# A change to a kernel

A Trainium2 kernel in raw Bass. Each change is traced through the code before it is run; then its result is given, and at the end why.

## The inputs

From the reference program:

~~~python
kernel_name = 'mk_seq_postln_d1_jaxref_r8_6c5482'
~~~

The reference program's inputs, by name, type and shape:

~~~text
L0_attn_x: float32 [32, 256, 128]
L0_attn_W_attn: float32 [384, 128]
L0_attn_W_proj: float32 [128, 128]
L0_attn_lora_attn_A: float32 [128, 64]
L0_attn_lora_attn_B: float32 [64, 384]
L0_attn_lora_proj_A: float32 [128, 64]
L0_attn_lora_proj_B: float32 [64, 128]
L0_attn_bn_gamma: float32 [384]
L0_attn_bn_beta: float32 [384]
L0_ffn_router_ln_scale: float32 [128]
L0_ffn_router_ln_bias: float32 [128]
L0_ffn_router_w: float32 [8, 128]
L0_ffn_router_b: float32 [8]
L0_ffn_expert_ln_scale: float32 [8, 128]
L0_ffn_expert_ln_bias: float32 [8, 128]
L0_ffn_w1: float32 [8, 512, 128]
L0_ffn_b1: float32 [8, 512]
L0_ffn_w2: float32 [8, 128, 512]
L0_ffn_b2: float32 [8, 128]
~~~

## The kernel

This version passes the check below. Parts that the changes do not touch are left out, as marked.

~~~python
import math
from contextlib import ExitStack
import concourse.bass as bass
from concourse import mybir
F32 = mybir.dt.float32
BF16 = mybir.dt.bfloat16
F16 = mybir.dt.float16
I32 = mybir.dt.int32
U32 = mybir.dt.uint32
ALU = mybir.AluOpType
ACT = mybir.ActivationFunctionType
AXX = mybir.AxisListType.X
P = 128
# ... lines 14 to 16 left out
EPS_FFN = 1e-6
class Progress:
    def __init__(self, eng, sem):
        self.eng, self.sem, self.base, self.n = eng, sem, 0, 0
    def did(self, ins):
        ins.then_inc(self.sem, 1)
        self.n += 1
    def settle(self, at=None):
        self.eng.wait_ge(self.sem, self.base + (self.n if at is None else at))
def wait(eng, sem, value):
    if isinstance(value, int) and value <= 0:
        return
    eng.wait_ge(sem, value)
def run_steps(eng, step, total, unroll, front, back, progress=None, per_loop=0):
# ... lines 31 to 33 left out
    if loops:
# ... lines 35 to 41 left out
                assert progress.n - start == per_loop, (progress.n - start, per_loop)
        if progress:
# ... lines 44 to 54 stand in the diff
    TPB = T // P
    CAP = NTOK + P
# ... lines 57 to 60 left out
    NPART = E + 1
# ... lines 62 to 64 left out
    DATA, FIRST, TOK, MEAN, ROOT, ROOT0 = E, E + P, E + P + 1, E + P + 2, E + P + 3, E + P + 4
    XW = ROOT0 + 1
    VW = E + P
# ... lines 68 to 70 left out
    with ExitStack() as ctx:
        def sb(name, shape, dt=F32):
            return ctx.enter_context(nc.sbuf_tensor(name, shape, dt))
        def sem(name):
            return ctx.enter_context(nc.semaphore(name))
        bank = [ctx.enter_context(nc.psum_tensor(f"bank{i}", [P, 512], F32)) for i in range(8)]
        xT = sb("xT", [P, NTOK])
        x_all = sb("x_all", [P, NT, XW])
        w1T = sb("w1T", [P, E, H])
        w2T = sb("w2T", [P, E, HC, P])
# ... lines 81 to 83 left out
        def carver(region):
            used = [0]
            def carve(shape):
                n, at = 1, used[0]
# ... lines 88 to 96 left out
        ident = sb("ident", [P, P])
        ident_b = sb("ident_b", [P, P], BF16)
        mask_b = sb("mask_b", [P, 2 * P], BF16)
        before = sb("before", [P, P], F16)
        not_before = sb("not_before", [P, P], F16)
        ones_h = sb("ones_h", [P, P], F16)
        ones = sb("ones", [P, P])
        ones_b = sb("ones_b", [P, P], BF16)
        zeros = sb("zeros", [P, P])
        inv_c = sb("inv_c", [1, P])
# ... lines 107 to 131 stand in the diff
        scr3 = sb("scr3", [P, 3, P])
        bn = sb("bn", [P, 5, 3])
# ... lines 134 to 136 left out
        s_cov, s_proj, s_var, s_rstd, s_qk, s_m, s_vw, s_mt, s_cv = [sem(n) for n in (
            "s_cov", "s_proj", "s_var", "s_rstd", "s_qk", "s_m", "s_vw", "s_mt", "s_cv")]
        wpmT = sb("wpmT", [P, P])
        wp2 = sb("wp2", [P, P])
# ... lines 141 to 144 left out
        wvvT = sb("wvvT", [P, E + VW])
        cv = sb("cv", [P, VW])
        cv3 = sb("cv3", [P, TPB * (E + VW)], BF16)
# ... lines 148 to 172 stand in the diff
        nmax, rsum = sb("nmax", [P, 2, TPB]), sb("rsum", [P, U, TPB])
        rinv = sb("rinv", [P, 2, TPB])
# ... lines 175 to 187 left out
        (s_z, s_v, s_zs, s_vs, s_sc, s_mx, s_p, s_pt, s_pts, s_y, s_oh, s_rk, s_pos, s_mv6, s_ln, s_rr, s_ge,
         s_yr) = [sem(n) for n in (
            "s_z", "s_v", "s_zs", "s_vs", "s_sc", "s_mx", "s_p", "s_pt", "s_pts", "s_y", "s_oh", "s_rk",
            "s_pos", "s_mv6", "s_ln", "s_rr", "s_ge", "s_yr")]
        s_scat = [sem(f"s_scat{i}") for i in range(ROWS)]
        n0_h = sb("n0_h", [P, E], F16)
        n0 = sb("n0", [P, E])
        base = sb("base", [P, 2, NPART])
# ... lines 196 to 221 left out
        LATE_GE = 2
        s_padd = [sem("s_padd0"), sem("s_padd1")]
        XR, YR = 4, 16
# ... lines 225 to 244 left out
        s_comb, s_mv, s_pw, s_sh, s_os, s_out = [sem(n) for n in ("s_comb", "s_mv", "s_pw", "s_sh", "s_os", "s_out")]
        s_scaled, s_first = sem("s_scaled"), sem("s_first")
        s_yb = [sem(f"s_yb{i}") for i in range(U)]
        s_own_dve, s_own_pool = sem("s_own_dve"), sem("s_own_pool")
        def own_wait(eng, s_own):
            eng.sem_inc(s_own, 1)
        out_v = out.rearrange("b (j p) c -> b p j c", p=P)
        y_v = ybuf[0:2 * NTOK, :].rearrange("(b t p k) c -> b p t (k c)", t=TPB, p=P, k=2)
        zero_col = sb("zero_col", [P, 1])
        def x_row(b, t):
            return x_all[:, b * TPB + t, DATA:DATA + P]
        def x_cols(b, t, first, end):
            return x_all[:, b * TPB + t, first:end]
        def of_batch(b):
            return slice(b * TPB, (b + 1) * TPB)
# ... lines 260 to 275 stand in the diff
                sp.dma_start(queue[DUMMY:DUMMY + E * P, :].rearrange("(a p) c -> p a c", p=P),
                             pad_rows[:, g * E:(g + 1) * E, :]).then_inc(s_zero, 16)
            def pad(g, e):
                end = sp.value_load(ends_i[0:1, g, e:e + 1], min_val=e * CAP, max_val=e * CAP + NTOK)
                sp.dma_start(queues[g][bass.ds(end, P), :], pad_rows[:, g * E + e, :]).then_inc(s_padd[g], 16)
            def group_ready(g, n_batch):
                for q in range(ROWS):
                    sp.wait_ge(s_scat[q], SCAT * len(range(q, n_batch, ROWS)))
                sp.wait_ge(s_padd[g], 16 * E)
            def load_rows(j, slot, queue):
                wait(sp, s_gt, j - XR + 1)
                wait(sp, s_ix, j - XR + 1)
                row = sp.value_load(tab_row[0:1, bass.ds(j, 1)], min_val=0, max_val=DUMMY + (E - 1) * P)
                sp.dma_start(xg[:, slot], queue[bass.ds(row, P), :]).then_inc(s_xg[slot], 16)
            sp.wait_ge(s_pad, 1)
            sp.wait_ge(s_pad2, 1)
# ... lines 292 to 294 left out
            sp.wait_ge(s_tab, 1)
            sp.wait_ge(s_sc, NB)
# ... lines 297 to 310 left out
            def results_written(n_tiles):
                for q in range(YR):
                    sp.wait_ge(s_yo[q], 16 * len(range(q, n_tiles, YR)))
            group_ready(1, NB)
            sp.wait_ge(s_tab, 2)
# ... lines 316 to 335 left out
                store(n)
            sp.wait_ge(s_out, 16 * NB)
# ... lines 338 to 343 stand in the diff
            pg.did(pool.memset(ones_h[:], 1.0))
# ... lines 345 to 352 stand in the diff
            pg.did(pool.iota(iota_e[:], [[1, E]], base=0, channel_multiplier=0, allow_small_or_imprecise_dtypes=True))
            pg.did(pool.iota(g_iota[:], [[1, NPART]], base=1, channel_multiplier=0,
                             allow_small_or_imprecise_dtypes=True))
            for g in range(2):
                pg.did(pool.iota(look[:, g, 1, 0:E], [[1, E]], base=0, channel_multiplier=0,
# ... lines 358 to 372 left out
            pg.did(pool.affine_select(out=ident[:], in_=ones[:], pattern=[[-1, P]], compare_op=ALU.is_equal,
                                      fill=0.0, base=0, channel_multiplier=1))
            pg.did(pool.affine_select(out=ident_b[:], in_=ones_b[:], pattern=[[-1, P]], compare_op=ALU.is_equal,
# ... lines 376 to 381 stand in the diff
                                      fill=0.0, base=0, channel_multiplier=1))
            pg.settle()
            pool.sem_inc(s_const, 1)
            pg.did(pool.memset(pad_rows[:, :, 0:P], 0.0))
            pg.did(pool.memset(pad_rows[:, :, P:P + 1], -1.0))
# ... lines 387 to 390 left out
            pool.sem_inc(s_rows, 1)
# ... lines 392 to 394 left out
            pg.did(pool.iota(pad_rows[:, :, P + 1:P + 2], [[P, 2 * E], [0, 1]], base=2 * NTOK + 2 * E * P,
                             channel_multiplier=1, allow_small_or_imprecise_dtypes=True))
            pg.settle()
            pool.sem_inc(s_pad2, 1)
            def scatter(b):
                pool.wait_ge(s_pos, b + 1)
                own_wait(pool, s_own_pool)
                for t in range(TPB):
                    for c in range(2):
                        pool.indirect_dma_start(
                            out=queues[b >= NB0], out_offset=bass.IndirectOffsetOnAxis(pos_i[:, b, t, c:c + 1], 0),
                            in_=x_all[:, b * TPB + t, DATA:DATA + W], in_offset=None).then_inc(s_scat[b % ROWS], 16)
# ... lines 407 to 418 left out
            def add_scaled(n):
# ... lines 420 to 422 left out
                pool.tensor_tensor(rows, rows, yb[:, n % U, :, 0, :], ALU.add).then_inc(s_comb, 1)
            BETWEEN = 6
            for j in range(NTILE0):
# ... lines 426 to 428 left out
                if j == 24:
                    last = slice((NB - LATE_GE) * TPB, NT)
                    pool.wait_ge(s_gd, 1)
                    pool.tensor_tensor(ge[:, last], e_col[:, 0:LATE_GE * TPB], gd[:, last], ALU.pow).then_inc(s_gel, 1)
# ... lines 433 to 445 left out
            root(NB - 1)
        s_fold_pe, s_fold_dve = sem("s_fold_pe"), sem("s_fold_dve")
# ... lines 448 to 500 stand in the diff
                              stop=(r == NT - 1))
# ... lines 502 to 525 stand in the diff
            mm(tally, ones_h[:], base_h[:].rearrange("p t e -> p (t e)"), start=True, stop=False,
               skip_group_check=True)
            def rank_rest(s):
                for t in range(TPB):
# ... lines 530 to 535 stand in the diff
                wait(pe, s_vs, b)
                mm(bank[1][:, 0:TPB * (E + VW)], ones_b[:], cv3[:], start=True, stop=False)
            def start_scores(b):
                wait(pe, s_p, b - 1)
                mm(bank[2 + b % 2][:, 0:2 * P], ident_b[:], mask_b[:], start=True, stop=False)
            def make_v(b):
                for t in range(TPB):
                    last = mm(bank[1][:, t * (E + VW):(t + 1) * (E + VW)], xT[:, b * T + t * P:b * T + (t + 1) * P],
                              wvvT[:], start=False, stop=(t == TPB - 1))
                last.then_inc(s_v, 1)
            def scores(b, s):
# ... lines 547 to 549 left out
                mm(sc[:, 0:P], zT[:, s, 0:P], x0, start=False, stop=False)
                mm(sc[:, P:2 * P], zT[:, s, P:T], x1, start=False, stop=True)
                mm(sc[:, 2 * P:3 * P], zT[:, s, P:T], x0, start=True, stop=True).then_inc(s_sc, 1)
            def attend_step(k, q, use, known):
# ... lines 554 to 565 stand in the diff
                if has[-1]:
                    make_z(k + 1)
                    start_v(k + 1)
                    start_scores(k + 1)
                if has[4]:
                    b, s = k - 4, k % 2
                    pe.wait_ge(s_oh, b + 1)
                    wait(pe, s_pos, b)
# ... lines 574 to 577 left out
                    add(1, before, m_sum[:, s, 1, :], start=False, stop=False).then_inc(s_rk, 1)
                if has[-1]:
                    make_v(k + 1)
                if has[1]:
# ... lines 582 to 587 stand in the diff
                if has[-1]:
                    scores(k + 1, (q + 1) % 2)
                if has[1]:
# ... lines 591 to 593 left out
                    wait(pe, s_yr, b)
                    v0, v1 = vs[:, (q - 1) % U, 0, :], vs[:, (q - 1) % U, 1, :]
# ... lines 596 to 607 stand in the diff
                    spread_table(0)
            def spread_table(g):
                pe.wait_ge(s_tabp, g + 1)
                for kind in range(2):
                    mm(bank[6][0:1, kind * P:(kind + 1) * P], tab_p[:, g, kind:kind + 1], ident[:], start=True,
                       stop=True)
                mm(bank[6][:, 2 * P:3 * P], ones[:], tab_d[:, g, :], start=True, stop=True).then_inc(s_tabt, 1)
# ... lines 615 to 620 stand in the diff
                if known is None or known < NTILE:
                    pe.wait_ge(s_xn, k + 1)
                    wait(pe, s_gts, k - 1)
                    tr(bank[q % 2][:, 0:P], xg[:, q % XR, 0:P], ident[:]).then_inc(s_gt, 1)
                if known is None or 0 <= known - 1 < NTILE:
# ... lines 626 to 628 left out
                    wait(pe, s_hs, j - 1)
                    for h in range(HC):
                        last = mm(bank[2 + s][:, h * P:(h + 1) * P], w1c[:, (q - 1) % XR, h * P:(h + 1) * P],
                                  xgT[:, s, :], start=True, stop=True)
                    last.then_inc(s_h, 1)
                if known is None or 0 <= known - 2 < NTILE:
                    j, s = k - 2, q % 2
                    pe.wait_ge(s_hs, j + 1)
                    wait(pe, s_ys, j - 1)
                    if known == 3:
                        pe.wait_ge(s_yr, NB)
                    for h in range(HC):
                        last = mm(bank[4 + s][:, 0:P], hs[:, s, h, :],
                                  w2T[:, bass.ds(e, 1), h, :].rearrange("p a d -> p (a d)"),
                                  start=(h == 0), stop=(h == HC - 1))
                    last.then_inc(s_yy, 1)
# ... lines 645 to 655 left out
                ffn_step(k, k % (2 * XR), k // (2 * XR), k)
        @block.scalar
# ... lines 658 to 690 stand in the diff
                wait(act, s_sc, b - 1)
                cp(zT[:, b % 2, :], bank[0][:, 0:T], bias=u_z[:]).then_inc(s_zs, 1)
            def copy_v(b):
                act.wait_ge(s_v, b + 1)
                wait(act, s_y, b - U + 1)
                from_x = bank[1][:, 0:2 * (E + VW)].rearrange("p (t c) -> p t c", t=TPB)
                cp(x_all[:, of_batch(b), 0:E], from_x[:, :, 0:E])
                cp(vs[:, b % U], from_x[:, :, E:E + VW]).then_inc(s_vs, 1)
            def roots(b):
# ... lines 700 to 703 left out
                act.activation(lnv[:, s, :, 0], var, ACT.Ln, bias=eps_1[:],
                               scale=1.0 + EPS_FFN).then_inc(s_ln, 1)
                act.wait_ge(s_ln, b + 1)
                act.activation(x_all[:, of_batch(b), ROOT:ROOT0 + 1], lnv[:, s], ACT.Exp, scale=-0.5).then_inc(s_rr, 1)
            def attend_step(k, q, use, known):
# ... lines 709 to 715 stand in the diff
                    copy_v(k + 1)
                if has[1]:
                    b, s = k - 1, (k - 1) % 2
# ... lines 719 to 728 stand in the diff
                    wait(act, s_pt, b - 1)
                    wait(act, s_yr, b - U + 1)
                    act.activation(pr[:, s, 0, :], bank[2 + s][:, 0:P], ACT.Exp, bias=nmax[:, s, 0:1],
                                   accum_out=rsum[:, b % U, 0:1])
                    act.activation(pr[:, s, 1:3, :].rearrange("p t c -> p (t c)"), bank[2 + s][:, P:3 * P], ACT.Exp,
                                   bias=nmax[:, s, 1:2], accum_out=rsum[:, b % U, 1:2]).then_inc(s_p, 1)
# ... lines 735 to 742 left out
            def fetch_w1(k, q):
                e = act.value_load(tab_e[0:1, bass.ds(k, 1)], min_val=0, max_val=E - 1)
                wait(act, s_h, k - XR + 1)
                cp(w1c[:, q % XR, :], w1T[:, bass.ds(e, 1), :].rearrange("p a h -> p (a h)"),
                   bias=zero_col[:]).then_inc(s_w1s, 1)
            def ffn_step(k, q, use, known):
                if known is None or known < NTILE:
                    act.wait_ge(s_gt, k + 1)
                    wait(act, s_h, k - 1)
                    cp(xgT[:, q % 2, :], bank[q % 2][:, 0:P], bias=one_col[:]).then_inc(s_gts, 1)
# ... lines 753 to 759 left out
            def norm(n):
                act.wait_ge(s_sh, n + 1)
                for t in range(TPB):
                    row = x_all[:, n * TPB + t, DATA:DATA + P]
                    last = act.activation(row, row, ACT.Identity, bias=sh7[:, n % U, t:t + 1],
                                          scale=r7[:, n % U, t:t + 1])
                last.then_inc(s_os, 1)
            def scale_second(n):
                act.wait_ge(s_yb[n % U], (n // U) * 16 + 16)
                for t in range(TPB):
                    row = yb[:, n % U, t, 0, :]
                    last = act.activation(row, row, ACT.Identity, bias=zero_col[:],
                                          scale=gates[:, n * TPB + t, 1:2])
# ... lines 773 to 801 left out
        def _(v):
            pg = Progress(v, s_dve)
# ... lines 804 to 855 stand in the diff
                op(v.tensor_tensor_reduce(scr3[:, g, :], pj[:, g, 0:P], wn[:, g, :], 1.0, EPS_BN, ALU.mult, ALU.add,
                                          bn[:, MSQ, g:g + 1]))
            op(v.tensor_copy(bn[:, MEAN_Y, :], pj[:, :, P]))
            pg.settle()
# ... lines 860 to 867 stand in the diff
            op(v.scalar_tensor_tensor(out=s01[:], in0=bn[:, SCALE, 0:1], scalar=float(C) ** -0.5, in1=bn[:, SCALE, 1:2],
                                      op0=ALU.mult, op1=ALU.mult))
            op(v.tensor_tensor(bn[:, SQ, :], bn[:, MEAN_Y, :], bn[:, SCALE, :], ALU.mult))
# ... lines 871 to 877 left out
            v.sem_inc(s_qk, 1)
# ... lines 879 to 881 left out
            v.sem_inc(s_qk, 1)
# ... lines 883 to 886 left out
            v.sem_inc(s_mt, 1)
            v.wait_ge(s_vw, 1)
# ... lines 889 to 895 stand in the diff
                                 cvp[32 * n:32 * n + 1, n, :].unsqueeze(1).to_broadcast([1, TPB, VW])))
# ... lines 897 to 905 stand in the diff
                if known == COUNT0:
                    pg.settle()
                    with nc.allow_low_precision(reason="whole numbers up to 2 * NT"):
                        v.tensor_reduce(n0_h[:], oh_all[:, 0:NB0 * TPB].rearrange("p t k e -> p e (t k)"),
                                        AXX, ALU.add).then_inc(s_n0, 1)
                b2, s2, b3, s3, b4 = k - 2, k % 2, k - 3, (k - 3) % 2, k - 4
# ... lines 912 to 933 left out
                if has[2]:
                    v.wait_ge(s_y, b2 + 1)
                    pg.settle()
                    for t in range(TPB):
                        last = v.scalar_tensor_tensor(
# ... lines 939 to 961 left out
                if has[2]:
                    pg.settle(made_st)
                    for t in range(TPB):
                        last = v.bn_aggr(x_cols(b2, t, MEAN, MEAN + 2), st6[:, t, :])
# ... lines 966 to 981 left out
                if has[4]:
                    pg.settle(made_ohr)
                    with nc.allow_low_precision(reason="whole numbers below 2**24"):
                        v.tensor_reduce(pos_i[:, b4], ohr[:], AXX, ALU.add).then_inc(s_pos, 1)
# ... lines 986 to 989 left out
                    op(v.reciprocal(rinv[:, (k - 1) % 2, :], rsum[:, (k - 1) % U, :]))
                if has[3]:
# ... lines 992 to 999 stand in the diff
                                   ALU.logical_shift_right))
                pg.settle()
                v.sem_inc(s_pad, 1)
# ... lines 1003 to 1025 left out
            def take_table(g):
                here = slice(g * NTILE0, g * NTILE0 + N_TILES[g])
# ... lines 1028 to 1132 left out
            def combine_late(n):
                if n < NB:
                    v.wait_ge(s_yb[n % U], (n // U) * 16 + 16)
                    for ins in add_rows(n, 1):
                        last = ins
# ... lines 1138 to 1160 left out
NAMES = ("x", "W_attn", "W_proj", "lora_attn_A", "lora_attn_B", "lora_proj_A", "lora_proj_B", "bn_gamma", "bn_beta")
FFN_NAMES = ("router_ln_scale", "router_ln_bias", "router_w", "router_b", "expert_ln_scale", "expert_ln_bias",
             "w1", "b1", "w2", "b2")
def kernel(**inputs):
    import numpy as np
# ... lines 1166 to 1175 stand in the diff
    build(nc, *args, out)
    r = run_bass_kernel_spmd(nc, [arrays], core_ids=[0])
    return r.results[0]["out"]
~~~

## The check

Each version is built for the chip and then run in the instruction-level simulator with its race detector on. The run must end, and the outputs must be finite and agree with the reference within bounds. A version can fail by a data race, a semaphore race, a deadlock, NaN or inf, wrong values, a read of memory that it has not written, or a refusal by the build. The simulator fills memory that was never written with NaN and refuses most reads of bytes that still belong to an earlier tile.

## Change 1, to the kernel above

~~~diff
--- before.py
+++ after.py
@@ -44,11 +44,10 @@
             progress.base, progress.n = 0, start + loops * per_loop
     for k in range(front + loops * unroll, total):
         step(k, k % unroll, k // unroll, k)
-def build(nc, x, w_attn, w_proj, la_a, la_b, lp_a, lp_b, gamma, beta, r_ls, r_lb, r_w, r_b,
-          e_ls, e_lb, w1, b1, w2, b2, out):
+def build(nc, x, x_t, wide, low, r_b, w1_t, b1_rows, w2_t, b2, out):
     NB, T, C = x.shape
-    E, H, _ = w1.shape
-    R = la_a.shape[1]
+    _, E, H = w1_t.shape
+    R = low.shape[0]
     HC = H // P
     NTOK = NB * T
     NT = NTOK // P
@@ -107,25 +106,31 @@
         iota_e = sb("iota_e", [P, E])
         part = sb("part", [P, 1])
         one_col = sb("one_col", [P, 1])
-        s_const = sem("s_const")
-        s_mat, s_par, s_go = sem("s_mat"), sem("s_par"), sem("s_go")
-        N_MAT, N_PARAM = 6, 6
+        N_SMALL, N_WARM = 3, 7
+        s_const, s_b1f, s_wr = sem("s_const"), sem("s_b1f"), sem("s_wr")
+        s_small, s_go = sem("s_small"), sem("s_go")
         s_dve, s_pool = sem("s_dve"), sem("s_pool")
         CH = 4
         NCH = NT // CH
         pad_rows = sb("pad_rows", [P, 2 * E, W])
         s_x = [sem(f"s_x{c}") for c in range(NCH)]
-        s_one, s_tr, s_ev, s_gram = sem("s_one"), sem("s_tr"), sem("s_ev"), sem("s_gram")
+        s_xt = [sem(f"s_xt{c}") for c in range(NCH)]
+        s_one, s_gram, s_warm = sem("s_one"), sem("s_gram"), sem("s_warm")
         x_chunks = x.rearrange("b t c -> (b t) c").rearrange("(n j p) c -> n p j c", j=CH, p=P)
-        wa = sb("wa", [P, 3, P])
-        wp = sb("wp", [P, P])
-        aA, aB = sb("aA", [P, R]), sb("aB", [R, 3 * P])
-        pA, pB = sb("pA", [P, R]), sb("pB", [R, P])
-        gb = sb("gb", [P, 2, 3])
-        rls, rlb = sb("rls", [P, 1]), sb("rlb", [P, 1])
-        rwT, rb = sb("rwT", [P, E]), sb("rb", [1, E])
-        aAT, pAT = sb("aAT", [R, P]), sb("pAT", [R, P])
-        wm = sb("wm", [P, 3, P])
+        wide_s, low_s = sb("wide_s", wide.shape), sb("low_s", low.shape)
+        def taker(tile):
+            at = [0]
+            def take(n):
+                at[0] += n
+                return tile[:, at[0] - n:at[0]]
+            return take
+        take = taker(wide_s)
+        waT, wp, wpT, rwT, lsT, ldT = take(3 * P), take(P), take(P), take(E), take(E), take(E)
+        gb = take(6).rearrange("p (n a) -> p n a", n=2)
+        rls, rlb = take(1), take(1)
+        take = taker(low_s)
+        aB, aAT, pB, pAT = take(3 * P), take(P), take(P), take(P)
+        rb = sb("rb", [1, E])
         wmT = sb("wmT", [P, 3 * P])
         wn = sb("wn", [P, 3, P])
         cov = sb("cov", [P, P + 1])
@@ -148,25 +153,19 @@
         cvp = sb("cvp", [P, 3, VW], BF16)
         rls_bc, rlb_bc = sb("rls_bc", [P, P]), sb("rlb_bc", [P, P])
         r_bias = sb("r_bias", [P, E])
-        w_rows = sb("w_rows", [P, 2 * E * H])
-        w2n = w_rows[:, 0:E * H].rearrange("p (e h) -> p e h", e=E)
-        w1n = w_rows[:, E * H:2 * E * H].rearrange("p (e k d) -> p e k d", e=E, k=HC)
-        EARLY_X = 12
-        FOLD_STEP, X_STEP = 1, 3
-        W_STEP = X_STEP + NCH - EARLY_X
-        W1_FIRST = 2
-        W_ORDER = [("w1", e) for e in range(W1_FIRST)] + [("w2", e) for e in range(E)] + [
-            ("w1", e) for e in range(W1_FIRST, E)]
-        def chunk_bank(c):
-            return (0, 1, 6)[c % 3] if c < 9 else (1, 6, 1)[c - 9] if c < EARLY_X else 6
-        def chunk_after(c):
-            return max([n + 1 for n in range(c) if chunk_bank(n) == chunk_bank(c)], default=0)
-        b1c = sb("b1c", [P, E * HC])
-        ls_bc, ld_bc = sb("ls_bc", [P, E * P]), sb("ld_bc", [P, E * P])
-        w1s = sb("w1s", [P, HC, P])
-        w1k = sb("w1k", [P, HC])
+        w1r = sb("w1r", [P, E, H])
+        dl = sb("dl", [P, E])
+        fold_l = sb("fold_l", [P, E, P])
+        b1f = sb("b1f", [P, H])
+        b1p = sb("b1p", [P, H], BF16)
+        b1s = sb("b1s", [P, H], BF16)
+        own = sb("own", [P, E])
+        pick_b = sb("pick_b", [P, E, P], BF16)
+        W1_FIRST = 3
+        def fold_bank(e):
+            return bank[(6, 4, 5)[e] if e < W1_FIRST else 6]
         s_w1 = [sem(f"s_w1_{e}") for e in range(E)]
-        s_w2, s_ls, s_w1p, s_wt, s_wc = [sem(n) for n in ("s_w2", "s_ls", "s_w1p", "s_wt", "s_wc")]
+        s_w2, s_wt, s_wc, s_dl, s_fl, s_b1s = [sem(n) for n in ("s_w2", "s_wt", "s_wc", "s_dl", "s_fl", "s_b1s")]
         U = 4
         zT = sb("zT", [P, 2, T])
         vs = sb("vs", [P, U, TPB, VW])
@@ -260,16 +259,22 @@
         block = ctx.enter_context(nc.Block())
         @block.sync
         def _(sp):
-            def load_w1(e):
-                sp.dma_start(w1n[:, e], w1[e].rearrange("(p k) d -> p k d", k=HC)).then_inc(s_w1[e], 16)
             def load_chunk(c):
                 sp.dma_start(x_all[:, c * CH:(c + 1) * CH, DATA:DATA + P], x_chunks[c]).then_inc(s_x[c], 16)
-            for c in range(NCH):
+            def load_columns(c):
+                here = slice(c * CH * P, (c + 1) * CH * P)
+                sp.dma_start(xT[:, here], x_t[:, here]).then_inc(s_xt[c], 16)
+            for c in range(0, NCH, 2):
                 load_chunk(c)
+            load_columns(0)
             for e in range(E):
-                load_w1(e)
+                sp.dma_start(w1r[:, e], w1_t[:, e]).then_inc(s_w1[e], 16)
+                if e >= W1_FIRST:
+                    load_columns(e - W1_FIRST + 1)
+            for c in range(E - W1_FIRST + 1, NCH):
+                load_columns(c)
             for e in range(E):
-                sp.dma_start(w2n[:, e, :], w2[e]).then_inc(s_w2, 16)
+                sp.dma_start(w2T[:, e], w2_t[:, e]).then_inc(s_w2, 16)
             sp.dma_start(b2_bc[:], b2.rearrange("e d -> (e d)").partition_broadcast(P)).then_inc(s_go, 16)
             sp.wait_ge(s_rows, 1)
             for g, queue in enumerate(queues):
@@ -338,6 +343,7 @@
         @block.gpsimd
         def _(pool):
             pg = Progress(pool, s_pool)
+            pool.memset(pick_b[:, 0, :], 0.0).then_inc(s_warm, 1)
             pool.memset(x_all[:, :, FIRST:FIRST + 1], 1.0).then_inc(s_one, 1)
             pg.did(pool.memset(ones[:], 1.0))
             pg.did(pool.memset(ones_b[:], 1.0))
@@ -345,8 +351,7 @@
             pg.did(pool.memset(cv3[:], 0.0))
             pg.did(pool.iota(base_h[:], [[0, TPB], [CAP // P, E]], base=0, channel_multiplier=0,
                              allow_small_or_imprecise_dtypes=True))
-            pg.did(pool.memset(zeros[:], 0.0))
-            pg.did(pool.memset(inv_c[:], 1.0 / C))
+            pg.did(pool.memset(own[:], 0.0))
             pg.did(pool.memset(one_col[:], 1.0))
             pg.did(pool.memset(zero_col[:], 0.0))
             pg.did(pool.memset(mask_b[:], 0.0))
@@ -376,6 +381,10 @@
                                       fill=0.0, base=0, channel_multiplier=1))
             pg.did(pool.affine_select(out=mask_b[:], in_=mask_b[:], pattern=[[0, 2], [-1, P]], compare_op=ALU.is_ge,
                                       fill=MASKED, base=0, channel_multiplier=1))
+            for n in range(3):
+                pg.did(pool.affine_select(out=own[:], in_=own[:], pattern=[[-1, E]], compare_op=ALU.not_equal,
+                                          fill=1.0 / C, base=-32 * n, channel_multiplier=1))
+                pg.settle()
             pg.did(pool.affine_select(out=before[:], in_=ones_h[:], pattern=[[1, P]], compare_op=ALU.is_gt,
                                       fill=0.0, base=0, channel_multiplier=-1))
             pg.did(pool.affine_select(out=not_before[:], in_=ones_h[:], pattern=[[-1, P]], compare_op=ALU.is_ge,
@@ -448,53 +457,40 @@
         @block.tensor
         def _(pe):
             mm, tr = pe.matmul, pe.transpose
-            pe.wait_ge(s_one, 1)
             gram = bank[7][:, 0:P + 1]
+            pe.wait_ge(s_warm, 1)
+            for n in range(N_WARM):
+                mm(bank[6][:, 0:P], pick_b[:, 0, :], pick_b[:, 0, :], start=True, stop=True)
             def fold_round(r):
                 wait(pe, s_fold_dve, r)
                 if r == 0:
+                    pe.wait_ge(s_small, 16 * N_SMALL)
+                    for a in range(3):
+                        mm(bank[4][:, a * P:(a + 1) * P], aB[:, a * P:(a + 1) * P], aAT, start=True, stop=True)
+                    last = mm(bank[2][:, 0:P], pB, pAT, start=True, stop=True)
+                else:
                     pe.wait_ge(s_const, 1)
-                    pe.wait_ge(s_mat, 16 * N_MAT)
-                    tr(bank[5][0:R, 0:P], aA[:], ident[:])
-                    last = tr(bank[5][0:R, P:2 * P], pA[:], ident[:])
-                elif r == 1:
-                    mm(bank[3][:, 0:3 * P], aAT[:], aB[:], start=True, stop=True)
-                    mm(bank[2][:, 0:P], wp[:], ident[:], start=True, stop=False)
-                    last = mm(bank[2][:, 0:P], pB[:], pAT[:], start=False, stop=True)
-                elif r == 2:
-                    for a in range(3):
-                        tr(bank[4][:, a * P:(a + 1) * P], wm[:, a, :], ident[:])
-                    mm(bank[2][:, P:2 * P], wp[:], wpmT[:], start=True, stop=True)
-                    last = mm(bank[2][:, 2 * P:3 * P], wpmT[:], wp[:], start=True, stop=True)
-                else:
-                    mm(bank[2][:, 3 * P:3 * P + E], rls_bc[:], rwT[:], start=True, stop=True)
-                    mm(bank[2][:, 3 * P + E:3 * P + 2 * E], rlb_bc[:], rwT[:], start=True, stop=False)
+                    mm(bank[2][:, P:2 * P], wp, wpmT[:], start=True, stop=True)
+                    mm(bank[2][:, 2 * P:3 * P], wpmT[:], wp, start=True, stop=True)
+                    mm(bank[2][:, 3 * P:3 * P + E], rls_bc[:], rwT, start=True, stop=True)
+                    mm(bank[2][:, 3 * P + E:3 * P + 2 * E], rlb_bc[:], rwT, start=True, stop=False)
                     mm(bank[2][:, 3 * P + E:3 * P + 2 * E], ones[0:1, :], rb[:], start=False, stop=True)
                     for g in range(3):
                         last = tr(bank[5][:, g * P:(g + 1) * P], wmT[:, g * P:(g + 1) * P], ident[:])
                 last.then_inc(s_fold_pe, 1)
-            ROUND_AFTER_CHUNK = {4: 0, 6: 1, 9: 2, 12: 3}
-            def transpose_chunk(c):
-                wait(pe, s_ev, chunk_after(c))
-                for t in range(CH):
-                    last = tr(bank[chunk_bank(c)][:, t * P:(t + 1) * P], x_all[:, c * CH + t, DATA:DATA + P], ident[:])
-                last.then_inc(s_tr, 1)
-            def transpose_weights(n):
-                kind, e = W_ORDER[n]
-                if n == 0:
-                    pe.wait_ge(s_ev, NCH)
-                wait(pe, s_wc, n)
-                if kind == "w1":
-                    pe.wait_ge(s_w1p, e + 1)
-                else:
-                    pe.wait_ge(s_w2, 16 * E)
-                by_part = w2n[:, e, :].rearrange("d (p k) -> d k p", k=HC)
-                for h in range(HC):
-                    last = tr(bank[6][:, h * P:(h + 1) * P], w1n[:, e, h, :] if kind == "w1" else by_part[:, h, :],
-                              ident[:])
-                last.then_inc(s_wt, 1)
+            ROUND_AFTER_CHUNK = {4: 0, 8: 1}
+            def fold_w1(e):
+                pe.wait_ge(s_w1[e], 16)
+                if e == 0:
+                    pe.wait_ge(s_fl, 1)
+                    pe.wait_ge(s_b1s, 1)
+                wait(pe, s_wc, e if e > W1_FIRST else e - W1_FIRST + 1)
+                mm(fold_bank(e)[:], fold_l[:, e, :], w1r[:, e], start=True, stop=False)
+                mm(fold_bank(e)[:], pick_b[:, e, :], b1s[:], start=False, stop=True).then_inc(s_wt, 1)
             for c in range(NCH):
                 pe.wait_ge(s_x[c], 16)
+                if c == 0:
+                    pe.wait_ge(s_one, 1)
                 for t in range(CH):
                     r = c * CH + t
                     last = mm(gram, x_all[:, r, DATA:DATA + P], x_all[:, r, DATA:DATA + P + 1], start=(r == 0),
@@ -502,24 +498,20 @@
                 if c in ROUND_AFTER_CHUNK:
                     fold_round(ROUND_AFTER_CHUNK[c])
             last.then_inc(s_gram, 1)
-            for c in range(2):
-                transpose_chunk(c)
             pe.wait_ge(s_cov, 1)
-            mm(bank[2][:, 3 * P + 2 * E:3 * P + 3 * E], wp2[:], wvvT[:, 0:E], start=True, stop=True)
             for g in range(3):
                 last = mm(bank[3][:, g * (P + 1):(g + 1) * (P + 1)], wmT[:, g * P:(g + 1) * P], cov[:], start=True,
                           stop=True)
             last.then_inc(s_proj, 1)
-            for c in range(2, 9):
-                transpose_chunk(c)
+            mm(bank[2][:, 3 * P + 2 * E:3 * P + 3 * E], wp2[:], wvvT[:, 0:E], start=True, stop=True).then_inc(s_wr, 1)
+            for e in range(W1_FIRST):
+                fold_w1(e)
             pe.wait_ge(s_qk, 1)
             mm(bank[2][:, 0:P], wn[:, 0, :], wn[:, 1, :], start=True, stop=True)
             mm(bank[2][:, P:P + 1], wn[:, 1, :], t01[:], start=True, stop=True).then_inc(s_m, 1)
             pe.wait_ge(s_qk, 2)
             mm(bank[3][:, 0:VW], wn[:, 2, :], wp2T[:], start=True, stop=True)
             mm(bank[3][:, VW:2 * VW], tv_bc[:], wp2T[:], start=True, stop=True).then_inc(s_vw, 1)
-            for c in range(9, EARLY_X - 1):
-                transpose_chunk(c)
             tally = bank[7][:, 0:TPB * E]
             def add(t, weights, m, **kw):
                 return mm(bank[7][:, t * E:(t + 1) * E], weights[:], m, skip_group_check=True, **kw)
@@ -530,6 +522,8 @@
                     add(t, not_before, m_sum[:, s, t, :], start=False, stop=False)
                 return add(0, ones_h, m_sum[:, s, 1, :], start=False, stop=False)
             def make_z(b):
+                if b % (CH // TPB) == 0:
+                    pe.wait_ge(s_xt[b * TPB // CH], 16)
                 wait(pe, s_zs, b)
                 mm(bank[0][:, 0:T], MT[:], xT[:, b * T:(b + 1) * T], start=True, stop=True).then_inc(s_z, 1)
             def start_v(b):
@@ -554,12 +548,9 @@
                 has = {d: known is None or 0 <= known - d < NB for d in (-1, 1, 4)}
                 if known == 0:
                     pe.wait_ge(s_mt, 1)
-                    pe.wait_ge(s_ev, chunk_after(9))
                     make_z(0)
-                    transpose_chunk(EARLY_X - 1)
                     start_scores(0)
                     scores(0, 0)
-                    pe.wait_ge(s_ev, EARLY_X)
                     pe.wait_ge(s_cv, 1)
                     start_v(0)
                     make_v(0)
@@ -582,6 +573,8 @@
                     b, s = k - 1, (q - 1) % 2
                     pe.wait_ge(s_p, b + 1)
                     wait(pe, s_pts, b)
+                    if known == 1:
+                        pe.wait_ge(s_wc, W1_FIRST)
                     for n in range(3):
                         last = tr(bank[4][:, n * P:(n + 1) * P], pr[:, s, n, :], ident[:])
                     last.then_inc(s_pt, 1)
@@ -596,12 +589,10 @@
                     mm(bank[5][:, 0:VW], prT[:, s, 0, :], v0, start=True, stop=True)
                     mm(bank[5][:, VW:2 * VW], prT[:, s, 2, :], v0, start=True, stop=False)
                     mm(bank[5][:, VW:2 * VW], prT[:, s, 1, :], v1, start=False, stop=True).then_inc(s_y, 1)
-                if X_STEP <= k < W_STEP:
-                    transpose_chunk(EARLY_X + k - X_STEP)
-                elif W_STEP <= k < W_STEP + 2 * E:
-                    transpose_weights(k - W_STEP)
+                if k + W1_FIRST < E:
+                    fold_w1(k + W1_FIRST)
                 if known == COUNT0:
-                    pe.wait_ge(s_wc, 2 * E)
+                    pe.wait_ge(s_wc, E)
                     pe.wait_ge(s_n0, 1)
                     mm(bank[6][:, 3 * P:3 * P + E], ones_h[:], n0_h[:], start=True, stop=True).then_inc(s_n0t, 1)
                 if known == COUNT0 + 2:
@@ -615,6 +606,7 @@
             run_steps(pe, attend_step, NB + 2, U, NB + 2, 0)
             pe.wait_ge(s_vs, NB)
             pe.wait_ge(s_tab, 1)
+            pe.wait_ge(s_w2, 16 * E)
             def ffn_step(k, q, use, known):
                 if known is None or known >= 2:
                     e = pe.value_load(tab_e[0:1, bass.ds(k - 2, 1)], min_val=0, max_val=E - 1)
@@ -658,33 +650,25 @@
         def _(act):
             def cp(out_, in_, bias=0.0):
                 return act.activation(out_, in_, ACT.Identity, bias=bias)
+            act.dma_start(low_s[:], low).then_inc(s_small, 16)
+            act.dma_start(wide_s[:], wide).then_inc(s_small, 16)
+            act.dma_start(rb[:], r_b.unsqueeze(0)).then_inc(s_small, 16)
             act.preload_act_table_set("natural_log_exp_and_others")
-            for dst, src in ((aA[:], la_a), (pA[:], lp_a), (aB[:], la_b), (pB[:], lp_b), (wp[:], w_proj),
-                             (wa[:], w_attn.rearrange("(i a) c -> i a c", a=3))):
-                act.dma_start(dst, src).then_inc(s_mat, 16)
-            with nc.allow_non_contiguous_dma(reason="small parameters, transposed"):
-                for dst, src in ((rls[:], r_ls.unsqueeze(1)), (rlb[:], r_lb.unsqueeze(1)),
-                                 (rb[:], r_b.unsqueeze(0)), (rwT[:], r_w.rearrange("e d -> d e")),
-                                 (gb[:, 0, :], gamma.rearrange("(a p) -> p a", p=P)),
-                                 (gb[:, 1, :], beta.rearrange("(a p) -> p a", p=P))):
-                    act.dma_start(dst, src).then_inc(s_par, 16)
-                act.wait_ge(s_x[11], 16)
-                act.dma_start(b1c[:].rearrange("p (e k) -> p e k", e=E),
-                              b1.rearrange("e (p k) -> p e k", k=HC)).then_inc(s_ls, 16)
-            for dst, src in ((ls_bc[:], e_ls), (ld_bc[:], e_lb)):
-                act.dma_start(dst, src.rearrange("e d -> (e d)").partition_broadcast(P)).then_inc(s_ls, 16)
+            for c in range(1, NCH, 2):
+                act.dma_start(x_all[:, c * CH:(c + 1) * CH, DATA:DATA + P], x_chunks[c]).then_inc(s_x[c], 16)
+                if c == 3:
+                    act.dma_start(b1f[:], b1_rows).then_inc(s_b1f, 16)
             act.wait_ge(s_const, 1)
-            def copy_chunk(c):
-                act.wait_ge(s_tr, c + 1)
-                cp(xT[:, c * (CH * P):(c + 1) * (CH * P)], bank[chunk_bank(c)][:], bias=zero_col[:]).then_inc(s_ev, 1)
-            def copy_weights(n):
-                act.wait_ge(s_wt, n + 1)
-                kind, e = W_ORDER[n]
-                dst = w1T[:, e, :] if kind == "w1" else w2T[:, e].rearrange("p h d -> p (h d)")
-                last = cp(dst, bank[6][:], bias=zero_col[:])
-                last.then_inc(s_wc, 1)
-            for c in range(EARLY_X - 1):
-                copy_chunk(c)
+            act.wait_ge(s_dl, 1)
+            for e in range(E):
+                last = act.activation(fold_l[:, e, :], ident[:], ACT.Identity, bias=dl[:, e:e + 1],
+                                      scale=lsT[:, e:e + 1])
+            last.then_inc(s_fl, 1)
+            def copy_w1(e):
+                act.wait_ge(s_wt, e + 1)
+                cp(w1T[:, e, :], fold_bank(e)[:], bias=zero_col[:]).then_inc(s_wc, 1)
+            for e in range(W1_FIRST):
+                copy_w1(e)
             act.wait_ge(s_mt, 1)
             def copy_z(b):
                 act.wait_ge(s_z, b + 1)
@@ -709,7 +693,6 @@
                 has = {d: 0 <= k - d < NB for d in (-1, 0, 1, 2, 4)}
                 if k == 0:
                     copy_z(0)
-                    copy_chunk(EARLY_X - 1)
                     copy_v(0)
                 if has[-1]:
                     copy_z(k + 1)
@@ -719,10 +702,8 @@
                     act.wait_ge(s_pt, b + 1)
                     wait(act, s_y, b - 1)
                     cp(prT[:, s].rearrange("p t c -> p (t c)"), bank[4][:, 0:3 * P]).then_inc(s_pts, 1)
-                if X_STEP < k <= W_STEP:
-                    copy_chunk(EARLY_X + k - 1 - X_STEP)
-                elif W_STEP < k <= W_STEP + 2 * E:
-                    copy_weights(k - 1 - W_STEP)
+                if 0 < k <= E - W1_FIRST:
+                    copy_w1(k - 1 + W1_FIRST)
                 if has[0]:
                     b, s = k, k % 2
                     act.wait_ge(s_mx, b + 1)
@@ -804,52 +785,49 @@
             def op(ins):
                 pg.did(ins)
             v.wait_ge(s_const, 1)
-            def of_expert(bc, e):
-                return bc[:, e * P:(e + 1) * P].unsqueeze(1).to_broadcast([P, HC, P])
-            def fold_expert(e, part):
-                w = w1n[:, e]
-                if part == 0:
-                    v.wait_ge(s_w1[e], 16)
-                    for k in range(HC):
-                        op(v.tensor_tensor_reduce(w1s[:, k, :], w[:, k, :], ld_bc[:, e * P:(e + 1) * P], 1.0 / C,
-                                                  b1c[:, e * HC + k:e * HC + k + 1], ALU.mult, ALU.add,
-                                                  w1k[:, k:k + 1]))
-                elif part == 1:
-                    op(v.tensor_tensor(w, w, of_expert(ls_bc, e), ALU.mult))
-                    pg.settle()
-                else:
-                    v.tensor_tensor(w, w, w1k[:].unsqueeze(2).to_broadcast([P, HC, P]), ALU.add).then_inc(s_w1p, 1)
             def fold_round(r):
                 v.wait_ge(s_fold_pe, r + 1)
                 if r == 0:
-                    op(v.tensor_copy(aAT[:], bank[5][0:R, 0:P]))
-                    op(v.tensor_copy(pAT[:], bank[5][0:R, P:2 * P]))
-                elif r == 1:
-                    op(v.tensor_tensor(wm[:].rearrange("p a c -> p (a c)"), bank[3][:, 0:3 * P],
-                                       wa[:].rearrange("p a c -> p (a c)"), ALU.add))
-                    op(v.tensor_copy(wpmT[:], bank[2][:, 0:P]))
-                elif r == 2:
-                    op(v.tensor_copy(wmT[:].rearrange("c (i a) -> c a i", a=3),
-                                     bank[4][:, 0:3 * P].rearrange("c (a i) -> c a i", a=3)))
+                    op(v.tensor_tensor(wmT[:].rearrange("c (i a) -> c a i", a=3),
+                                       bank[4][:, 0:3 * P].rearrange("c (a i) -> c a i", a=3),
+                                       waT.rearrange("c (i a) -> c a i", a=3), ALU.add))
+                    op(v.tensor_tensor(wpmT[:], bank[2][:, 0:P], wpT, ALU.add))
+                else:
                     op(v.tensor_copy(wp2T[:, E:VW], bank[2][:, P:2 * P]))
                     op(v.tensor_copy(wp2[:], bank[2][:, 2 * P:3 * P]))
-                    v.wait_ge(s_par, 16 * N_PARAM)
-                    op(v.tensor_scalar(rls_bc[:], ones[:], rls[:], 1.0 / C, ALU.mult, ALU.mult))
-                    op(v.tensor_scalar(rlb_bc[:], ones[:], rlb[:], None, ALU.mult))
-                else:
                     op(v.tensor_copy(wn[:].rearrange("p a c -> p (a c)"), bank[5][:, 0:3 * P]))
-                    op(v.scalar_tensor_tensor(out=wvvT[:, 0:E], in0=rwT[:], scalar=rls[:],
+                    op(v.scalar_tensor_tensor(out=wvvT[:, 0:E], in0=rwT, scalar=rls,
                                               in1=bank[2][:, 3 * P:3 * P + E], op0=ALU.mult, op1=ALU.subtract))
                     op(v.tensor_copy(r_bias[:], bank[2][:, 3 * P + E:3 * P + 2 * E]))
                 pg.settle()
                 v.sem_inc(s_fold_dve, 1)
-            for r in range(4):
-                fold_round(r)
+            v.wait_ge(s_small, 16 * N_SMALL)
+            op(v.tensor_tensor(dl[:], ldT, lsT, ALU.subtract))
+            op(v.tensor_scalar(rls_bc[:], ones[:], rls, 1.0 / C, ALU.mult, ALU.mult))
+            op(v.tensor_scalar(rlb_bc[:], ones[:], rlb, None, ALU.mult))
+            pg.settle()
+            op(v.tensor_scalar(dl[:], dl[:], 1.0 / C, None, ALU.mult))
+            pg.settle()
+            v.sem_inc(s_dl, 1)
+            op(v.tensor_copy(pick_b[:], own[:].unsqueeze(2).to_broadcast([P, E, P])))
+            fold_round(0)
+            v.wait_ge(s_b1f, 16)
+            op(v.tensor_copy(b1p[:], b1f[:]))
+            pg.settle()
+            op(v.tensor_copy(b1s[0:32, :], b1p[0:32, :]))
+            op(v.tensor_tensor(b1f[:], b1f[:], b1p[:], ALU.subtract))
+            pg.settle()
+            fold_round(1)
+            op(v.tensor_copy(b1p[:], b1f[:]))
+            pg.settle()
+            op(v.tensor_copy(b1s[32:64, :], b1p[32:64, :]))
+            op(v.tensor_tensor(b1f[:], b1f[:], b1p[:], ALU.subtract))
+            pg.settle()
+            op(v.tensor_copy(b1s[64:P, :], b1f[64:P, :]))
+            pg.settle()
+            v.sem_inc(s_b1s, 1)
             v.wait_ge(s_gram, 1)
             v.tensor_scalar(cov[:], bank[7][:, 0:P + 1], 1.0 / NTOK, None, ALU.mult).then_inc(s_cov, 1)
-            v.wait_ge(s_ls, 48)
-            op(v.tensor_tensor(ld_bc[:], ld_bc[:], ls_bc[:], ALU.subtract))
-            op(v.tensor_scalar(b1c[:], b1c[:], 1.0 / C, None, ALU.mult))
             v.wait_ge(s_proj, 1)
             pj = bank[3][:, 0:3 * (P + 1)].rearrange("p (g c) -> p g c", g=3)
             for g in range(3):
@@ -860,8 +838,8 @@
             op(v.tensor_tensor(bn[:, SQ, :], bn[:, MEAN_Y, :], bn[:, MEAN_Y, :], ALU.mult))
             pg.settle()
             v.tensor_tensor(bn[:, MSQ, :], bn[:, MSQ, :], bn[:, SQ, :], ALU.subtract).then_inc(s_var, 1)
+            v.wait_ge(s_wr, 1)
             op(v.tensor_copy(wp2T[:, 0:E], bank[2][:, 3 * P + 2 * E:3 * P + 3 * E]))
-            fold_expert(0, 0)
             v.wait_ge(s_rstd, 1)
             op(v.tensor_tensor(bn[:, SCALE, :], rstd[:], gb[:, 0, :], ALU.mult))
             pg.settle()
@@ -889,7 +867,7 @@
             op(v.tensor_copy(cv[:], bank[3][:, VW:2 * VW]))
             op(v.tensor_copy(wvvT[:, E:E + VW], bank[3][:, 0:VW]))
             pg.settle()
-            for n in range(3):
+            def split_constant(n):
                 op(v.tensor_copy(cvp[:, n, :], cv[:]))
                 pg.settle()
                 op(v.tensor_copy(cv3[32 * n:32 * n + 1, :].rearrange("p (t c) -> p t c", t=TPB)[:, :, E:E + VW],
@@ -897,9 +875,7 @@
                 if n < 2:
                     op(v.tensor_tensor(cv[:], cv[:], cvp[:, n, :], ALU.subtract))
                 pg.settle()
-            v.sem_inc(s_cv, 1)
-            fold_expert(0, 1)
-            fold_expert(0, 2)
+            split_constant(0)
             rkb = bank[7][:, 0:TPB * E].rearrange("p (t e) -> p t e", e=E)
             def attend_step(k, q, use, known):
                 has = {d: 0 <= k - d < NB for d in (0, 1, 2, 3, 4)}
@@ -992,8 +968,10 @@
                     pg.settle(made_oh)
                     v.tensor_tensor(m_sum[:, s3], oh_all[:, of_batch(b3), 0, :], oh_all[:, of_batch(b3), 1, :],
                                     ALU.add).then_inc(s_oh, 1)
-                if 0 <= k - FOLD_STEP < 3 * (E - 1):
-                    fold_expert(1 + (k - FOLD_STEP) // 3, (k - FOLD_STEP) % 3)
+                if known == 0:
+                    for n in range(1, 3):
+                        split_constant(n)
+                    v.sem_inc(s_cv, 1)
             N_TILES = (NTILE0, NTILE - NTILE0)
             def list_group(g):
                 op(v.tensor_scalar(tiles_s[:, g, :], tiles_i[:, g, :], P.bit_length() - 1, None,
@@ -1166,10 +1144,32 @@
     import concourse.bacc as bacc
     from concourse.bass_utils import run_bass_kernel_spmd
     nc = bacc.Bacc("TRN2", target_bir_lowering=False, num_devices=1)
+    attn = {n: np.asarray(inputs["L0_attn_" + n]) for n in NAMES}
+    ffn = {n: np.asarray(inputs["L0_ffn_" + n]) for n in FFN_NAMES}
+    n_exp, hidden, width = ffn["w1"].shape
+    def by_column(a):
+        return a.reshape(-1, width).T
+    b1_rows = np.zeros((P, hidden), ffn["b1"].dtype)
+    for at in (0, 32, 64):
+        b1_rows[at:at + n_exp] = ffn["b1"]
+    laid = {
+        "x": attn["x"],
+        "x_t": attn["x"].reshape(-1, width).T,
+        "wide": np.concatenate([attn["W_attn"].T, attn["W_proj"], attn["W_proj"].T, ffn["router_w"].T,
+                                ffn["expert_ln_scale"].T, ffn["expert_ln_bias"].T, by_column(attn["bn_gamma"]),
+                                by_column(attn["bn_beta"]), by_column(ffn["router_ln_scale"]),
+                                by_column(ffn["router_ln_bias"])], axis=1),
+        "low": np.concatenate([attn["lora_attn_B"], attn["lora_attn_A"].T, attn["lora_proj_B"],
+                               attn["lora_proj_A"].T], axis=1),
+        "r_b": ffn["router_b"],
+        "w1_t": ffn["w1"].transpose(2, 0, 1),
+        "b1_rows": b1_rows,
+        "w2_t": ffn["w2"].reshape(n_exp, width, hidden // P, P).transpose(3, 0, 2, 1),
+        "b2": ffn["b2"],
+    }
     arrays, args = {}, []
-    for name in ["L0_attn_" + n for n in NAMES] + ["L0_ffn_" + n for n in FFN_NAMES]:
-        a = np.ascontiguousarray(inputs[name])
-        arrays[name] = a
+    for name, a in laid.items():
+        arrays[name] = np.ascontiguousarray(a)
         args.append(nc.dram_tensor(name, a.shape, mybir.dt.from_np(a.dtype), kind="ExternalInput").ap())
     shape = inputs["L0_attn_x"].shape
     out = nc.dram_tensor("out", shape, F32, kind="ExternalOutput").ap()
~~~

### Trace

1. The hunks, in order.
- `build` takes host-laid `x_t`, `wide`, `low`, `w1_t`, `b1_rows`, `w2_t`.
- Tiles and semaphores: `wide_s`, `low_s` and the slices of `taker` replace the small parameter tiles. `s_small`, `s_warm`, `s_xt`, `s_b1f`, `s_wr` are new.
- Weights: `w_rows`, `ls_bc`, `ld_bc` go. `w1r`, `fold_l`, `b1f/b1p/b1s`, `own`, `pick_b`, `fold_bank` (banks 6, 4, 5) arrive.
- SP: even x chunks, `xT`, `w1r` and `w2T` by DMA.
- Pool: memset of `pick_b[:, 0, :]`, and `own` built. Memsets of `zeros` and `inv_c` go.
- PE: seven warm matmuls into bank 6, two fold rounds, `fold_w1`, and an `s_xt` wait in `make_z`.
- ACT: small loads, odd x chunks, `fold_l`, `copy_w1`.
- DVE: `dl`, `pick_b`, the b1 split, `split_constant`.
- Host: array layouts.

2. Host layouts. `wide` runs 3P, P, P, E, E, E, 3, 3, 1, 1, which is the order of the `take` calls. `low` runs 3P, P, P, P, matching `aB, aAT, pB, pAT`. For w1, `transpose(2, 0, 1)` gives [c, e, h]. For w2, the reshape and `transpose(3, 0, 2, 1)` give [p, e, hc, c] with h = hc*P + p. The FFN takes hidden slice h*P:(h+1)*P of w1 with `w2T[:, e, h, :]`, so the permutations agree.

3. Fold round 0. `aB[:, a*P:(a+1)*P]` transposed times `aAT` gives [c, i] for block a. The old path transposed `wm`, which is A@B plus `wa`, to the same [c, (a i)] layout. Adding `waT` viewed as `c (i a) -> c a i` keeps the row index 3i+a. The projection adds `wpT` to (A@B)^T, as before. PE waits `s_small` 48, from three ACT DMAs of 16 each. The values close.

4. Fold round 1. PE waits `s_fold_dve` 1, which comes after the DVE reads of banks 4 and 2 and the settle. `rls_bc` and `rlb_bc` are written and settled before that. `wpmT` and `wmT` are settled too. Bank 5 is read by DVE only after `s_fold_pe` 2. Closed.

5. Does the w1 fold compute the old value? `fold_l[p,e,c]` = ls[p]*ident + (ld-ls)[p]/C. The product with `w1r` gives ls[c]*w[c,h] plus the weighted sum over C. `own` holds 1/C at p = e, 32+e, 64+e. `b1s` holds the bf16 head, the residual's head and the remaining residual in those row groups. The sum is b1/C, the constant the old code added. 1/128 is exact in bf16, and rows of `b1_rows` beyond the copies are zero. Closed.

6. `fold_w1` banks, with E = 8 as an illustration. For e=0,1,2 the wait values are -2, -1, 0, so none is issued. The banks are 6, 4, 5. Bank 4's DVE read precedes `s_fold_dve` 1. Bank 5's read precedes `s_b1s`, which e=0 waits for. For e=3 in bank 6, `s_wc` >= 1 covers the copy of e=0. For e=4 the wait is 4, covering e=3. For e=7 the wait is 7. Attention step 1 waits `s_wc` 3 before transposing into bank 4, and its write of bank 5 comes later still. The final wait for E agrees with one increment per expert.

7. Could the `s_wc` waits deadlock? ACT step k copies e=k+2 for k=1 to 5. PE step 1 waits for 4. ACT step 1 performs copy 3 after `s_pt` and `cp(prT...)`, both fed earlier in PE step 1. The last, e=7, is copied at k=5. No cycle.

8. Does moving the `cv3` split block step 0? PE issues `scores(0, 0)` before `pe.wait_ge(s_cv, 1)`. DVE step 0 can use those scores, then run splits 1 and 2 and raise `s_cv`. ACT's `copy_z(0)` precedes `copy_v(0)`. The printed lines show no cycle.

9. `xT`: batch 0 waits `s_xt[0]`, batch 2 waits `s_xt[1]`, and the last pair waits its own chunk. SP loads chunk 0, then chunks 1 to E-W1_FIRST among the w1 loads, then the remainder to NCH-1, each once. Each semaphore serves one DMA, so 16 is full completion, as the Trainium skill's DMA page requires. `w2T` is waited for with 16*E, the total of all its DMAs, before the FFN.

10. `s_wr`: bank 2's router product is written after `s_cov`. DVE waits `s_wr` before copying it. PE's next write of bank 2 follows `s_qk`, which comes after that copy. Closed. The b1 buffers are settled between split, subtract and reuse, and `s_b1s` covers `pick_b` before `fold_w1(0)` reads it.

11. What protects the earlier life of `pick_b`? Pool executes `pool.memset(pick_b[:, 0, :], 0.0).then_inc(s_warm, 1)`. PE waits `s_warm` 1 and issues seven copies of `mm(bank[6][:, 0:P], pick_b[:, 0, :], pick_b[:, 0, :], ...)`. Each reads partitions 0..127, 256 bytes per partition, as both stationary and moving operand. None carries an increment.
DVE executes `op(v.tensor_copy(pick_b[:], own[:].unsqueeze(2).to_broadcast([P, E, P])))`, which overwrites those same 256 bytes in its e=0 slice.

12. Is there an order from the seven reads to that write? The DVE waits ahead of it are `s_const`, `s_small` and its own `pg.settle()`. `s_const` is raised by Pool, which waits only for its own progress there in the printed lines. `s_small` is raised by three ACT DMAs issued before any ACT wait. `s_dl` is DVE's own outgoing increment. The first DVE wait on PE is `v.wait_ge(s_fold_pe, r + 1)` inside `fold_round(0)`, and that call follows the `pick_b` copy. PE's first increment after the warm matmuls is `last.then_inc(s_fold_pe, 1)` in round 0, so the path that would close the order arrives one statement too late.
The Trainium skill's architecture overview says engines run independently and order only through semaphores. Likely timing, with seven short matmuls ahead of the parameter DMAs, makes the reads finish early in practice but supplies no edge.

13. Are the values harmed? The warm output in bank 6 is discarded when `fold_w1(0)` starts with `start=True`, so the clash would show as a race report and not as wrong values. Bank 6 has no other early user in the printed lines.

14. Remaining places. `zeros` and `inv_c` lose their memsets. No printed line of the new version reads either, and hidden lines cannot be judged. Space falls: with E=8, H=512, `w_rows` alone frees 32 KiB per partition against 16 KiB for `w1r` and about 10 KiB for the other fold tiles. The regions behind `carver` are left out.

15. Weighing. Arithmetic, banks and counts close. The one missing edge is from the PE warm-up reads of `pick_b[:, 0, :]` to the DVE overwrite, absent on every schedule. A detector that follows semaphores should report it early, before any output. The remaining doubt is whether a write after a read that finished long before in simulated time is reported. The forecast is a data race on `pick_b`.

Verdict before the run: it fails with a data race (chance of passing: 27 in 100).

### Result

The version failed with a data race.

~~~text
RaceCondition: Single-core race (core 0)
WRITE(pick_b) without proper synchronization with prior op READ(pick_b) which is PE instruction #7, but this WRITE is only synchronized with PE instructions through #0.
Prior Instruction I-3461 :  PE Matmult out=[dt.float32@bank6_set:[[512, 128], [1, 128]]] in=[dt.bfloat16@pick_b_set:[[1024, 128], [1, 128]], dt.bfloat16@pick_b_set:[[1024, 128], [1, 128]]] start_tensor_calc=True stop_tensor_calc=True tile_size=(128, 128) tile_position=(0, 0) 
Current Instruction I-15712 : DVE TensorCopy out=[dt.bfloat16@pick_b_set:[[1024, 128], [1, 1024]]] in=[dt.float32@own_set:[[8, 128], [1, 8], [0, 128]]]  update:S[s_dve]++1
~~~

## Trying a fix

Steps 11 and 12 found this: PE instruction #7, I-3461, is the last of the N_WARM = 7 warm matmuls, and I-15712 is the DVE copy into `pick_b`, ordered only through PE #0. The repair must place that copy behind the `s_fold_pe` wait.

~~~diff
--- before.py
+++ after.py
@@ -810,6 +810,6 @@
             pg.settle()
             v.sem_inc(s_dl, 1)
+            fold_round(0)
             op(v.tensor_copy(pick_b[:], own[:].unsqueeze(2).to_broadcast([P, E, P])))
-            fold_round(0)
             v.wait_ge(s_b1f, 16)
             op(v.tensor_copy(b1p[:], b1f[:]))
~~~

The increment of `s_fold_pe` sits on a matmul issued after all seven warm reads, and matmuls complete in order, so the moved copy follows them and, through `s_warm`, the Pool memset. The settles before `s_b1s` still cover `pick_b` for `fold_w1(0)`, and no semaphore total changes. No new wait can form a cycle. What remains is a second fault hidden by this early report, such as one in left-out lines that use `zeros` or the banks. Chance of passing: 82 in 100.

The patched version passed the check.

The run confirms that the copy behind the `s_fold_pe` wait is accepted and that no second fault shows in this check; the patched version was not run on a chip. The patch cures the fault for the check with a real semaphore order. It keeps the warm-up and gives up the chance for the `pick_b` copy to run ahead of `fold_round(0)`. An increment on the last warm matmul, waited for by DVE, would also do, so the repair did not have to place the copy behind the `s_fold_pe` wait.

## Why change 1 failed

The deciding rule is that engines order only through semaphores, from the Trainium skill's architecture overview. Before the change neither `pick_b` nor the warm-up existed, so no edge was needed.

By the code, chip results would not suffer. The warm reads only produce sums in bank 6, which `fold_w1(0)` overwrites with `start=True`, and DVE's write of `pick_b` lands intact in either order.

On a chip. Only the checker objects to this; by the code and the pages no harm to the result on a chip follows (not run).

The trace in hindsight. The forecast was right, by the right cause. Steps 11 and 12 decided it: they show that the first PE-to-DVE edge comes one statement late. Step 13 holds that the values are unharmed. Step 8 rested partly on left-out lines of the DVE attention step. The result settles the doubt of step 15: the detector reported this write after a read for want of an order; its message gives no times. The pass of the patched version, which leaves the fold arithmetic, the semaphore counts and the banks alone, supports steps 3 to 10 in the simulator.

To carry over. When warm-up or dummy instructions borrow a buffer that is filled later, look for a semaphore path to the first real write from their last read, or from a later instruction that completes after that read. A discarded result does not remove the need for that edge in the check.
